# A change to a kernel

A Trainium2 kernel in Tile. Each change is traced through the code before it is run; then its result is given, and at the end why.

## The inputs

From the reference program:

~~~python
kernel_name = 'mk_seq_postln_d1_jaxref_r4_4c2e28'
~~~

The reference program's inputs, by name, type and shape:

~~~text
L0_attn_X: float32 [4, 2048, 256]
L0_attn_Wq: float32 [256, 256]
L0_attn_bq: float32 [256]
L0_attn_Wk: float32 [256, 256]
L0_attn_bk: float32 [256]
L0_attn_Wv: float32 [256, 256]
L0_attn_bv: float32 [256]
L0_ffn_router_w: float32 [256, 16]
L0_ffn_router_bias: float32 [16]
L0_ffn_expert_gate_w: float32 [15, 256, 128]
L0_ffn_expert_up_w: float32 [15, 256, 128]
L0_ffn_expert_down_w: float32 [15, 128, 256]
L0_ffn_conv_w: float32 [128, 256, 3]
L0_ffn_shared_up_w: float32 [256, 128]
L0_ffn_shared_down_w: float32 [128, 256]
~~~

## The kernel

This version passes the check below. Parts that the changes do not touch are left out, as marked.

~~~python
from contextlib import ExitStack
import concourse.bass as bass
import concourse.tile as tile
from concourse import mybir
from concourse.bass import ds
from concourse.masks import make_identity
from concourse._compat import with_exitstack
F32 = mybir.dt.float32
I32 = mybir.dt.int32
U32 = mybir.dt.uint32
AF = mybir.ActivationFunctionType
ALU = mybir.AluOpType
AX = mybir.AxisListType
PSUM = bass.MemoryType.PSUM
DRAM = bass.MemoryType.DRAM
P = 128
B, L, D = 4, 2048, 256
H, HD = 16, 16
BLK = 32
NB = L // BLK
NSEL = 256
NT = B * L
E, NI = 16, 128
TB = 512
NCHUNK = NT // TB
BIG = 1e30
GONE = -3e38
def bcast(ap, n):
    return ap.unsqueeze(len(ap.shape)).to_broadcast([*ap.shape, n])
def rep(ap, n):
    return ap.unsqueeze(1).to_broadcast([ap.shape[0], n, *ap.shape[1:]])
def constants(nc, pool):
# ... lines 33 to 43 stand in the diff
        t = pool.tile([P, 1], I32, tag=f"{name}_i", name=f"{name}_i")
        nc.vector.tensor_scalar(
            t, pi, shift, mask, op0=ALU.logical_shift_right, op1=ALU.bitwise_and
        )
# ... lines 48 to 51 left out
    j64 = bits("j64", 5, 3, 64)
# ... lines 53 to 55 left out
    base = pool.tile([P, 1], F32, tag="base", name="base")
    nc.vector.tensor_tensor(base, b1024, hh4, op=ALU.add)
    nc.vector.tensor_tensor(base, base, j1, op=ALU.add)
    modd = bits("modd", 4, 1, 2.0**-12)
    meven = pool.tile([P, 1], F32, tag="meven", name="meven")
    nc.vector.tensor_scalar(meven, modd, -1.0, 2.0**-12, op0=ALU.mult, op1=ALU.add)
    iota = pool.tile([P, 256], F32, tag="iota", name="iota")
    nc.gpsimd.iota(
        iota, pattern=[[1, 256]], base=0, channel_multiplier=0,
        allow_small_or_imprecise_dtypes=True,
    )
    eps = pool.tile([P, 1], F32, tag="eps", name="eps")
# ... lines 68 to 95 left out
    for a in range(2):
        half = slice(64 * a, 64 * a + 64)
        nc.vector.tensor_copy(
            pick[:, half].rearrange("p (e y x) -> p e y x", x=4, y=8),
            ident.rearrange("p (x a y e) -> p a e y x", x=4, a=2, y=8)[:, a],
        )
        nc.vector.tensor_copy(
            turn.rearrange("p (x a y e) -> p a e y x", x=4, a=2, y=8)[:, a],
# ... lines 104 to 119 stand in the diff
    ident = c["ident"]
    with ExitStack() as st:
        wp = st.enter_context(tc.tile_pool(name="a_w", bufs=1))
        p2 = st.enter_context(tc.tile_pool(name="a_2", bufs=3))
# ... lines 124 to 127 left out
        for i, (w, b) in enumerate(weights):
            wn = wp.tile([P, 2, D], F32, tag=f"wn{i}", name=f"wn{i}")
            nc.scalar.dma_start(out=wn, in_=w.rearrange("(o p) f -> p o f", p=P))
            bt = wp.tile([P, 2], F32, tag=f"bt{i}", name=f"bt{i}")
# ... lines 132 to 142 left out
        for ch in range(NCHUNK):
# ... lines 144 to 155 left out
            for i in range(3):
                for oc in range(2):
# ... lines 158 to 174 left out
                    eng = nc.sync if oc == 0 else nc.scalar
                    eng.dma_start(
                        out=tables[i][ds(ch * 16, 16), ds(oc * P, P), :].rearrange(
                            "n f q -> f n q"
                        ),
                        in_=pj.rearrange("p (n q) -> p n q", q=BLK),
                    )
def select_any(tc, c, sums, nd, keep):
    nc = tc.nc
    ident, iota = c["ident"], c["iota"]
    qsum, ksum, vsum = sums
    with ExitStack() as st:
        p1 = st.enter_context(tc.tile_pool(name="b_1", bufs=1))
# ... lines 188 to 193 stand in the diff
                band_i[half * 64 : half * 64 + 64, :],
                pattern=[[-1, NB]],
                base=0,
                channel_multiplier=1,
# ... lines 198 to 203 left out
        for par, m in enumerate((c["meven"], c["modd"])):
# ... lines 205 to 231 left out
        for b in range(B):
            for oc in range(2):
                for par in range(2):
                    eng = nc.sync if par == 0 else nc.scalar
# ... lines 236 to 245 left out
        at = p1.tile([P, NSEL], U32, tag="at", name="at")
# ... lines 247 to 263 left out
        blk = p1.tile([P, 2, NSEL], F32, tag="blk", name="blk")
# ... lines 265 to 275 left out
        nc.vector.tensor_scalar(
            code[:, 0:2, :], blk, 16.0, c["base"], op0=ALU.mult, op1=ALU.add
        )
        nc.vector.tensor_scalar(code[:, 2, :], qb, c["j64"], None, op0=ALU.add)
# ... lines 280 to 285 left out
            codeT.rearrange("p a t r -> p (a t r)"), code.rearrange("p a s -> p (a s)")
        )
        nc.vector.tensor_copy(keep["rows"], codeT[:, 0:2, :, :])
        nc.vector.tensor_copy(keep["code_f"], codeT[:, 3, :, :])
# ... lines 290 to 296 stand in the diff
        )
        nc.vector.tensor_copy(keep["code_s"], pc[:, 0:256].rearrange("p (t r) -> p t r", r=32))
        pth = psl.tile([P, 512], F32, tag="pl", name="pth")
        nc.tensor.transpose(pth[:, 0:P], top[:, NSEL // 8 - 1, 7:8].to_broadcast([P, P]), ident)
# ... lines 301 to 330 left out
        for g4 in range(8):
# ... lines 332 to 338 left out
            for i in range(4):
                n = 4 * g4 + i
                cc, oc, b = n // 8, (n // 4) % 2, n % 4
# ... lines 342 to 351 left out
def attend_any(tc, c, tables, keep, att):
    nc = tc.nc
    iota = c["iota"]
    rows_of = [t.rearrange("n (h d) q -> (n h) (d q)", d=HD) for t in tables]
    attv = att.rearrange("(b n q) (i j e d) -> b i j e n q d", b=B, n=NB, i=4, j=2, e=2)
    with ExitStack() as st:
        pg = st.enter_context(tc.tile_pool(name="c_g", bufs=3))
        p1 = st.enter_context(tc.tile_pool(name="c_1", bufs=1))
        p2 = st.enter_context(tc.tile_pool(name="c_2", bufs=2))
# ... lines 361 to 421 left out
            s["tiles"].append((sb, vt))
# ... lines 423 to 439 left out
            sb, vt = s["tiles"][tp]
# ... lines 441 to 472 left out
            hot = p1.tile([P, 8, 256], F32, tag="hot", name=f"hot{g}")
# ... lines 474 to 490 left out
            mx = p2.tile([P, 2, 33], F32, tag="mx", name=f"mx{g}")
# ... lines 492 to 558 left out
            s = {"tiles": []}
# ... lines 560 to 572 left out
NOFF = NSEL - NBAND
OT = (4 * NOFF + 31) // 32
# ... lines 575 to 584 left out
def prepare(tc, c, kf, x, weights, dram, nd, keep):
    nc = tc.nc
    ident = c["ident"]
    pe, dve, act, pool, sp = (
        InOrder(tc, e) for e in (nc.tensor, nc.vector, nc.scalar, nc.gpsimd, nc.sync)
    )
    with ExitStack() as st:
        wp = st.enter_context(tc.tile_pool(name="a_w", bufs=1))
        p1 = st.enter_context(tc.tile_pool(name="b_1", bufs=1))
        p2 = st.enter_context(tc.tile_pool(name="a_2", bufs=2))
# ... lines 595 to 598 left out
        pst = st.enter_context(tc.tile_pool(name="b_ps", bufs=1, space=PSUM))
# ... lines 600 to 606 left out
        for ch in range(3):
# ... lines 608 to 693 left out
        for half in range(2):
# ... lines 695 to 705 left out
        sums, qpar = [], []
# ... lines 707 to 711 left out
        off = p1.tile([P, 32, NB], F32, tag="off", name="off")
        lst = p1.tile([P, NB * NB // 2], F32, tag="lst", name="lst")
        R8 = ROUNDS * 8
        NS = OT * 32
# ... lines 716 to 824 left out
            at = p1.tile([P, R8], U32, tag="at", name="at")
# ... lines 826 to 909 left out
            blk = p1.tile([P, 2, NS], F32, tag="blk", name="blk")
# ... lines 911 to 949 left out
            dve.tensor_copy(keep["rows"][:, 0:2], coded[:, 0:2])
# ... lines 951 to 998 left out
        for ch in range(NCHUNK):
# ... lines 1000 to 1023 left out
        for g4 in range(9):
            if g4 < 8:
                lts[g4] = coarse_out(g4)
            ahead(1)
            if g4 > 0:
                coarse_sum(g4 - 1, lts.pop(g4 - 1))
# ... lines 1030 to 1036 stand in the diff
        InOrder(tc, e) for e in (nc.tensor, nc.vector, nc.scalar, nc.gpsimd, nc.sync)
    )
    def matmul(*args, **kw):
        return pe.matmul(*args, start=True, stop=True, **kw)
    rows_of = [dram[n].rearrange("n (h d) q -> (n h) (d q)", d=HD) for n in ("tabq", "tabk", "tabv")]
    NU = L // 256
    NX = L // P + 1
    NX0 = NX // 2 + 1
    GALL = 4 * B
    with ExitStack() as st:
        p1 = st.enter_context(tc.tile_pool(name="c_1", bufs=1))
        p2 = st.enter_context(tc.tile_pool(name="c_2", bufs=2))
        p3 = st.enter_context(tc.tile_pool(name="c_3", bufs=3))
        dp = st.enter_context(tc.tile_pool(name="c_d", bufs=1, space=DRAM))
        ps4 = st.enter_context(tc.tile_pool(name="c_p4", bufs=1, space=PSUM))
        ps2 = st.enter_context(tc.tile_pool(name="c_p2", bufs=1, space=PSUM))
        ps1 = st.enter_context(tc.tile_pool(name="c_p1", bufs=1, space=PSUM))
        NQ = 3
        KW = L + P
        qts, kts = [], []
        for i in range(NQ):
            qts.append(p1.tile([P, L], F32, tag=f"qt{i}", name=f"qt{i}"))
            kts.append(p1.tile([P, KW], F32, tag=f"kt{i}", name=f"kt{i}"))
        scratch = qts[NQ - 1]
        modf, k8, q8, t8 = (scratch[:, 256 * n : 256 * n + 256] for n in range(4))
        pool.iota(
            modf.rearrange("p (n q) -> p n q", q=BLK), pattern=[[1, 8], [0, BLK]], base=0,
            channel_multiplier=0, allow_small_or_imprecise_dtypes=True,
# ... lines 1065 to 1080 left out
        NO = 2
# ... lines 1082 to 1091 left out
        def begin(g):
            groups[g] = {
                "q": qts[g % NQ],
                "k": kts[g % NQ],
                "m": p3.tile([P, 2, 4, 8], F32, tag="m", name=f"m{g}"),
                "ob": p2.tile([P, 16, 4, 17], F32, tag="ob", name=f"ob{g}"),
            }
        def load(g, n):
# ... lines 1100 to 1112 left out
        def load_v(g, n, part):
# ... lines 1114 to 1122 left out
            x0, x1 = w0 + 2 * part, w0 + 2 * part + 2
            if n == 0 and part == 3:
                x1 = NX0
            if x0 == 0:
                pool.memset(v3[0:BLK, 0, :], 0.0)
            if x1 == NX:
                for q in range(1, 4):
                    pool.memset(v3[32 * q : 32 * q + 32, NX - 1 - w0, :], 0.0)
            a, z = max(x0, 1), min(x1, NX - 1)
            sp.dma_start(out=v3[BLK:P, x0 - w0 : z - w0, :], in_=src[0 : P - BLK, x0:z, :])
            sp.dma_start(
                out=v3[0:BLK, a - w0 : x1 - w0, :], in_=src[P - BLK : P, a - 1 : x1 - 1, :]
            )
        def row_max(g, u):
# ... lines 1137 to 1155 stand in the diff
        def lay_max(g, h):
            s = groups[g]
            pt = ps1.tile([P, 512], F32, tag="pt", name=f"pmt{g}_{h}")
            pe.transpose(pt[0:32, 0:P], s["m"][:, h].rearrange("p j w -> p (j w)"), ident)
            mt = p2.tile([32, P], F32, tag="mt", name=f"mt{g}_{h}")
            act.activation(mt, pt[0:32, 0:P], AF.Copy, scale=-1.0)
            for j in range(4):
                row = s["q"][32 * j + KROWS : 32 * j + KROWS + 1, 1024 * h : 1024 * h + 1024]
                sp.dma_start(
                    out=row.rearrange("o (w t) -> o w t", w=8), in_=mt[8 * j : 8 * j + 8, :]
                )
        def scores(g, u):
            s = groups[g]
            pa = ps4.tile([P, 4, 512], F32, tag="pa", name=f"ps{g}_{u}")
# ... lines 1170 to 1218 left out
        tiles = {}
# ... lines 1220 to 1265 left out
                d["pa"] = ps2.tile([P, 2, 8, 2, 32], F32, tag="px", name=f"pS{k}")
# ... lines 1267 to 1349 left out
        def off_scan(g):
            b, i = g // 4, g % 4
            s = groups[g]
            NS = OT * 32
# ... lines 1354 to 1369 left out
        def off_scale(g):
# ... lines 1371 to 1374 left out
            ts = range(OT * i // 4, (OT * i + OT - 1) // 4 + 1)
# ... lines 1376 to 1394 left out
        def off_hot(g, u):
            b, i = g // 4, g % 4
            s = groups[g]
            t0 = OT * i // 4
            if u == 0:
                code = p2.tile([P, 2, 3], F32, tag="codeg", name=f"codeg{g}")
                dve.tensor_scalar(
                    code, keep["code"][:, :, t0 : t0 + 3, b], -256.0 * i, None, op0=ALU.add
                )
                s["code"] = code
                s["hot"] = p1.tile([P, 2, 3, 256], F32, tag="hot", name=f"hot{g}")
                s["off"] = p2.tile([P, 18, 4, 16], F32, tag="oo", name=f"oo{g}")
            dve.tensor_tensor(
                s["hot"][:, u], rep(c["byq"], 3), bcast(s["code"][:, u], 256), op=ALU.is_equal
            )
        def off_sum(g, part):
# ... lines 1411 to 1433 stand in the diff
                dve.tensor_scalar(none, nm, 0.5, -1e9, op0=ALU.is_lt, op1=ALU.mult)
                dve.scalar_tensor_tensor(
                    mx, mx, 0.25, none, op0=ALU.mult, op1=ALU.add
                )
        def store_low(n):
            lv = keep["lw"].rearrange("p (c o b) x -> p b c o x", c=4, o=2)
            for cc in range(4):
                b, o, par = n // 4, n // 2 % 2, n % 2
                dst = dram["low"][b, 2 * o + cc // 2, :, :, 2 * (cc % 2) + par, :]
                sp.dma_start(
                    out=dst.rearrange("c w x -> w c x"),
                    in_=lv[par * 64 : par * 64 + 64, b, cc, o],
# ... lines 1446 to 1496 left out
        def merge_end(g):
# ... lines 1498 to 1501 left out
            for n in range(2):
                half = slice(8 * n, 8 * n + 8)
                sp.dma_start(
                    out=att[b * L : (b + 1) * L, 64 * i : 64 * i + 64].rearrange(
# ... lines 1506 to 1508 left out
                )
        sums = [p1.tile([P, 17, 32], F32, tag=f"o{t}", name=f"o{t}") for t in range(OT)]
        TURN = 2 * NU
        plan = [[] for _ in range(TURN * (GALL + 3))]
# ... lines 1513 to 1522 stand in the diff
        for g in range(GALL + 2):
            z, b, i = TURN * g, g // 4, g % 4
            if g < GALL and i == 0:
                for t in range(OT):
                    k, at = b * OT + t, z + 7 * t
                    put(at, off_scores, k, 0)
                    put(at, fetch, k + NO, 0)
                    put(at + 1, off_v, k)
                    put(at + 1, fetch, k + NO, 1)
                    put(at + 1, off_scores, k, 1)
                    put(at + 2, off_exp, k)
                    put(at + 2, fetch, k + NO, 2)
                    put(at + 3, off_turn, k)
# ... lines 1536 to 1540 left out
                    put(at + 6, off_store, k)
                    put(at + 6, take, k + NO, 1)
            if g < GALL:
                put(z + 11, lay_max, g, 0)
                put(z + TURN + 2, lay_max, g, 1)
                if g + 1 < GALL:
                    for n in range(8):
                        put(z + n + 2, load, g + 1, n)
            if 0 < g <= GALL:
                scan, scale, at = OWN[i]
                put(z + scan, off_pen, g - 1)
                put(z + scan, off_scan, g - 1)
                put(z + scan + 1, off_weights, g - 1)
# ... lines 1554 to 1560 stand in the diff
                        put(z + 2 + 2 * part, load_v, g - 1, 1, part)
            if g < GALL and g % 2 == 0:
                for part in range(4):
                    put(z + 11 + part, load_v, g, 0, part)
            if g > 1:
                put(z + 8, merge_exp, g - 2)
                put(z + 9, merge_weights, g - 2)
                put(z + 11, merge_band, g - 2)
                put(z + 12, merge_end, g - 2)
# ... lines 1570 to 1575 stand in the diff
        for n in range(8):
            load(0, n)
        for k in range(NO):
            blanks(k)
# ... lines 1580 to 1610 left out
def normalise(nc, pool, eps, z, out, name):
# ... lines 1612 to 1617 left out
    nc.scalar.activation(rs, mv[:, :, 1], AF.Sqrt, bias=eps)
    nc.vector.reciprocal(rs, rs)
    for j in range(4):
        nc.vector.tensor_scalar(
            out[:, j, :], z[:, j, :], mv[:, j, 0:1], rs[:, j : j + 1],
# ... lines 1623 to 1629 stand in the diff
MAXT = [(2 * n * TB + NE * (P - 1)) // P for n in SEGS]
TRASH = [n * P for n in MAXT]
def experts(tc, c, x, att, w, xs, out):
    nc = tc.nc
    ident, iota, eps = c["ident"], c["iota"], c["eps"]
    rw, rb, gw, uw, dw, cw, su, sd = w
    pe, dve, act, pool, sp = (
        InOrder(tc, e) for e in (nc.tensor, nc.vector, nc.scalar, nc.gpsimd, nc.sync)
    )
    with ExitStack() as st:
        wp = st.enter_context(tc.tile_pool(name="d_w", bufs=1))
        p1 = st.enter_context(tc.tile_pool(name="d_1", bufs=1))
        dp = st.enter_context(tc.tile_pool(name="d_d", bufs=1, space=DRAM))
        p2 = st.enter_context(tc.tile_pool(name="d_2", bufs=2))
        p3 = st.enter_context(tc.tile_pool(name="d_3", bufs=3))
        p4 = st.enter_context(tc.tile_pool(name="d_4", bufs=4))
        px = st.enter_context(tc.tile_pool(name="d_x", bufs=2))
        pg = st.enter_context(tc.tile_pool(name="d_g", bufs=6))
        ps_m = st.enter_context(tc.tile_pool(name="d_pm", bufs=2, space=PSUM))
        ps_h = st.enter_context(tc.tile_pool(name="d_ph", bufs=2, space=PSUM))
        ps_y = st.enter_context(tc.tile_pool(name="d_py", bufs=2, space=PSUM))
        ys = [dp.tile([TRASH[i], D], F32, tag=f"ys{i}", name=f"ys{i}") for i in range(NSEG)]
        accd = dp.tile([NT, D], F32, tag="accd", name="accd")
        dn = {}
        def load(ch):
            tok = ds(ch * TB, TB)
            d = dn[ch] = {}
            d["x"] = p3.tile([P, 4, D], F32, tag="xt", name=f"dx{ch}")
            sp.dma_start(out=d["x"], in_=x[tok, :].rearrange("(j p) f -> p j f", p=P))
# ... lines 1659 to 1674 stand in the diff
        act.dma_start(out=rbt, in_=rb.unsqueeze(0).to_broadcast([P, E]))
        cwn = wp.tile([P, D, 3], F32, tag="cwn", name="cwn")
        act.dma_start(out=cwn, in_=cw)
        sut = wp.tile([P, 2, NI], F32, tag="sut", name="sut")
        act.dma_start(out=sut, in_=su.rearrange("(k p) i -> p k i", p=P))
        sdt = wp.tile([P, D], F32, tag="sdt", name="sdt")
        act.dma_start(out=sdt, in_=sd)
        load(1)
        ones = wp.tile([P, 512], F32, tag="ones", name="ones")
        dve.memset(ones, 1.0)
        before = wp.tile([P, P], F32, tag="before", name="before")
        pool.memset(before, 1.0)
        pool.affine_select(
            out=before, in_=before, pattern=[[1, P]], compare_op=ALU.is_gt, fill=0.0,
            base=0, channel_multiplier=-1,
        )
        trash = wp.tile([P, 2, max(SEGT)], F32, tag="trash", name="trash")
        pool.iota(
            trash, pattern=[[P, 2], [2 * P, max(SEGT)]], base=0, channel_multiplier=1,
            allow_small_or_imprecise_dtypes=True,
# ... lines 1695 to 1697 left out
        def load_weights(e0):
# ... lines 1699 to 1720 left out
        seg_of = [i for i, n in enumerate(SEGS) for _ in range(n)]
        def begin(i):
            n = SEGT[i]
            def part(pl, tag, dt, k, *dims):
# ... lines 1725 to 1730 left out
            segs.append({
                "x1": part(px, "x1", F32, 1, D).rearrange("p (t f) -> p t f", f=D),
                "hot": part(px, "hot", F32, 2, E).rearrange("p (k e t) -> p k e t", k=2, e=E),
                "cnt": part(px, "cnt", F32, 1, E).rearrange("p (e t) -> p e t", e=E),
                "w": part(p3, "w", F32, 2).rearrange("p (k t) -> p k t", k=2),
                "pos": part(p3, "pos", I32, 2).rearrange("p (k t) -> p k t", k=2),
                "back": part(p3, "back", I32, 2).rearrange("p (k t) -> p k t", k=2),
                "sent": [],
                "of": px.tile([1, max(MAXT)], I32, tag="of", name=f"of{i}"),
            })
        def place_of(ch):
            i = seg_of[ch]
# ... lines 1743 to 1749 stand in the diff
            for j in range(4):
                dve.bn_stats(s[:, j, :], z[:, j, :])
            for j in range(4):
                dve.bn_aggr(mv[:, j, :], s[:, j, :])
            rs = p3.tile([P, 4], F32, tag="ln_rs", name=f"ln_rs{name}")
            act.activation(rs, mv[:, :, 1], AF.Sqrt, bias=eps)
# ... lines 1756 to 1766 left out
        def norm(ch):
            s, j0 = place_of(ch)
# ... lines 1769 to 1786 left out
        def logits(ch):
# ... lines 1788 to 1798 left out
            sc = p2.tile([P, 6, 4], F32, tag="sc", name=f"sc{ch}")
# ... lines 1800 to 1806 left out
        def gate(ch):
            d = dn[ch]
            xT = d["xT"]
            gp = ps_h.tile([P, TB], F32, tag="gp", name=f"gp{ch}")
            up = ps_h.tile([P, TB], F32, tag="up", name=f"up{ch}")
            for i in range(6):
                tap, k = i // 2, i % 2
                pe.matmul(
                    gp, lhsT=cwt[:, k, tap, :], rhs=xT[:, k, tap : tap + TB],
                    start=i == 0, stop=i == 5,
                )
            for k in range(2):
                pe.matmul(
                    up, lhsT=sut[:, k, :], rhs=xT[:, k, 2 : TB + 2], start=k == 0, stop=k == 1
# ... lines 1821 to 1828 stand in the diff
            pr, sc = d["pr"], d["sc"]
            dve.tensor_reduce(sc[:, 1, :], pr, axis=AX.X, op=ALU.add)
            dve.reciprocal(sc[:, 1, :], sc[:, 1, :])
            dve.tensor_tensor(pr, pr, bcast(sc[:, 1, :], E), op=ALU.mult)
            m8 = p2.tile([P, 4, 8], F32, tag="m8", name=f"m8_{ch}")
            i8 = p2.tile([P, 4, 8], U32, tag="i8", name=f"i8_{ch}")
# ... lines 1835 to 1840 stand in the diff
            dve.tensor_scalar(sc[:, 2, :], sc[:, 2, :], 1e-6, None, op0=ALU.add)
            dve.reciprocal(sc[:, 2, :], sc[:, 2, :])
            for i in range(2):
                o = s["hot"][:, i, :, j0 : j0 + 4]
                dve.tensor_tensor(
                    o, bcast(iota[:, 0:E], 4), rep(f2[:, :, i], E), op=ALU.is_equal
                )
                wt = s["w"][:, i, j0 : j0 + 4]
                dve.tensor_tensor(wt, m8[:, :, i], sc[:, 2, :], op=ALU.mult)
                dve.tensor_tensor(sc[:, 3 + i, :], wt, o[:, NE, :], op=ALU.mult)
                dve.tensor_tensor(wt, wt, sc[:, 3 + i, :], op=ALU.subtract)
            dve.tensor_tensor(sc[:, 5, :], sc[:, 3, :], sc[:, 4, :], op=ALU.add)
            dve.tensor_tensor(
                s["cnt"][:, :, j0 : j0 + 4],
                s["hot"][:, 0, :, j0 : j0 + 4],
# ... lines 1856 to 1883 stand in the diff
            cnt = s["cnt"].rearrange("p e t -> p (e t)")
            pa = ps_m.tile([P, TB], F32, tag="pm", name=f"pla{i}")
            pe.matmul(pa[:, 0:n], lhsT=before, rhs=cnt, start=True, stop=True)
            pb = ps_m.tile([P, TB], F32, tag="pm", name=f"plb{i}")
# ... lines 1888 to 1893 left out
            end, start, tiles, tend, adj = (sm[:, q, :] for q in range(5))
# ... lines 1895 to 1909 left out
            for k in range(2):
                hot = s["hot"][:, k]
# ... lines 1912 to 1930 left out
            dve.tensor_copy(s["of"][:, 0:mt], tf)
# ... lines 1932 to 1947 left out
        tiles = {}
# ... lines 1949 to 1972 left out
        def inner(i, t):
            d = tiles[i, t]
# ... lines 1975 to 1979 left out
            gu = ps_h.tile([P, TB], F32, tag="gp" if t % 2 else "up", name=f"gu{i}_{t}")
            for k in range(2):
                pe.matmul(
                    gu[:, 0 : 2 * NI], lhsT=d["xT"][:, k, :],
                    rhs=guw[:, ds(e, 1), k, :].rearrange("p o i -> p (o i)"),
                    start=k == 0, stop=k == 1,
# ... lines 1986 to 1993 stand in the diff
            pm = ps_m.tile([P, TB], F32, tag="pm", name=f"hT{i}_{t}")
            pe.transpose(pm[:, 0:P], d["h"], ident)
            hT = p3.tile([NI, P], F32, tag="hT", name=f"shT{i}_{t}")
            dve.tensor_copy(hT, pm[:, 0:P])
            d["hT"] = hT
        both = {}
        def outer(i, t):
            d = tiles.pop((i, t))
            py = ps_y.tile([P, 2, D], F32, tag="py", name=f"sy{i}_{t}")
            pe.matmul(
                py[:, 0, :], lhsT=d["hT"],
                rhs=dwt[:, ds(d["e"], 1), :].rearrange("p o f -> p (o f)"),
                start=True, stop=True,
            )
            if t % 2 == 0:
                both[i] = p3.tile([P, 2, D], F32, tag="sy", name=f"ysb{i}_{t}")
            act.copy(both[i][:, t % 2], py[:, 0, :])
            if t % 2 == 1:
                sp.dma_start(
                    out=ys[i][(t - 1) * P : (t + 1) * P, :].rearrange("(j p) f -> p j f", p=P),
                    in_=both[i],
                )
        fn = {}
        def final_load(ch):
            fn[ch] = {"got": []}
            acc = fn[ch]["acc"] = p3.tile([P, 4, D], F32, tag="acc", name=f"facc{ch}")
            sp.dma_start(
                out=acc, in_=accd[ds(ch * TB, TB), :].rearrange("(j p) f -> p j f", p=P)
            )
        def final_gather(ch, j):
            s, j0 = place_of(ch)
            for k in range(2):
                y = pg.tile([P, D], F32, tag=f"y{k}", name=f"y{ch}_{j}_{k}")
                pool.indirect_dma_start(
                    out=y, out_offset=None, in_=ys[seg_of[ch]],
                    in_offset=bass.IndirectOffsetOnAxis(
                        ap=s["back"][:, k, j0 + j : j0 + j + 1], axis=0
                    ),
                )
                fn[ch]["got"].append(y)
        def final_sum(ch, j):
            s, j0 = place_of(ch)
            acc, got = fn[ch]["acc"], fn[ch]["got"]
            for k in range(2):
                dve.scalar_tensor_tensor(
                    acc[:, j, :], got[2 * j + k], s["w"][:, k, j0 + j : j0 + j + 1],
                    acc[:, j, :], op0=ALU.mult, op1=ALU.add,
                )
        def final_stats(ch):
            fn[ch]["ln"] = stats(fn[ch]["acc"], f"b{ch}")
        def final_norm(ch):
            d = fn.pop(ch)
            ot = p3.tile([P, 4, D], F32, tag="at", name=f"dot{ch}")
            scale(d["acc"], ot, *d["ln"])
# ... lines 2048 to 2081 stand in the diff
                for j in range(4):
# ... lines 2083 to 2115 stand in the diff
                turn_h(*tile_at(n - 2))
@with_exitstack
def kernel_body(ctx: ExitStack, tc, x, wq, bq, wk, bk, wv, bv, *rest):
    *moe, out = rest
    nc = tc.nc
    xf = x.flatten_outer_dims()
    of = out.flatten_outer_dims()
    cpool = ctx.enter_context(tc.tile_pool(name="const", bufs=1))
    dpool = ctx.enter_context(tc.tile_pool(name="dram", bufs=1, space=DRAM))
    c = constants(nc, cpool)
    att = dpool.tile([NT, D], F32, tag="att", name="att")
    xs = [
# ... lines 2128 to 2132 left out
    dram = {
        "qT": dpool.tile([D, NT], F32, tag="qT", name="qT"),
        "kT": dpool.tile([D, NT], F32, tag="kT", name="kT"),
        "tabq": dpool.tile([B * NB, D, BLK], F32, tag="tabq", name="tabq"),
        "tabk": dpool.tile([B * NB, D, BLK], F32, tag="tabk", name="tabk"),
        "tabv": dpool.tile([B * NB, D, BLK], F32, tag="tabv", name="tabv"),
# ... lines 2139 to 2142 left out
    with tc.tile_pool(name="keepf", bufs=1) as kf:
        keep = {
            "rows": kf.tile([P, 3, OT, B], I32, tag="rows", name="rows"),
            "code": kf.tile([P, 2, OT, B], F32, tag="codes", name="codes"),
            "pen": kf.tile([P, 2, OT * 32], F32, tag="pens", name="pens"),
# ... lines 2148 to 2160 stand in the diff
                tables = [
                    dpool.tile([B * NB, D, BLK], F32, tag=f"tab{n}", name=f"tab{n}_any")
                    for n in "rst"
                ]
                keep = {}
# ... lines 2166 to 2174 left out
                ):
                    keep[name] = kp.tile(shape, dt, tag=name, name=name)
                with tc.tile_pool(name="sums", bufs=1) as sp:
                    sums = [
                        sp.tile([P, 2, B * NB], F32, tag=f"sum{n}", name=f"sum{n}") for n in "qkv"
                    ]
# ... lines 2181 to 2186 stand in the diff
    "L0_ffn_router_w", "L0_ffn_router_bias", "L0_ffn_expert_gate_w", "L0_ffn_expert_up_w",
    "L0_ffn_expert_down_w", "L0_ffn_conv_w", "L0_ffn_shared_up_w", "L0_ffn_shared_down_w",
]
_OUTS = [((B, L, D), "float32")]
def kernel(**inputs):
# ... lines 2192 to 2197 left out
    arrays, args = {}, []
    for name in _INS:
        a = _np.ascontiguousarray(inputs[name])
        arrays[f"in_{name}_dram"] = a
        args.append(
            nc.dram_tensor(
# ... lines 2204 to 2206 left out
    for i, (shape, dtype) in enumerate(_OUTS):
        dt = _mybir.dt.from_np(_np.dtype(dtype))
        args.append(nc.dram_tensor(f"out_{i}_dram", shape, dt, kind="ExternalOutput").ap())
# ... lines 2210 to 2213 left out
~~~

## The check

Each version is built for the chip and then run in the instruction-level simulator with its race detector on. The run must end, and the outputs must be finite and agree with the reference within bounds. A version can fail by a data race, a semaphore race, a deadlock, NaN or inf, wrong values, a read of memory that it has not written, or a refusal by the build. The simulator fills memory that was never written with NaN and refuses most reads of bytes that still belong to an earlier tile. Tile gives a tile its slot at its first write; tiles of one tag take their slots in the order in which the code first writes them, while other ready work may be reordered; a deadlock over slots is found when the kernel is built.

## Change 1, to the kernel above

~~~diff
--- before.py
+++ after.py
@@ -33,11 +33,6 @@
     c = {}
     ident = pool.tile([P, P], F32, tag="ident", name="ident")
     make_identity(nc, ident)
-    perm = pool.tile([P, P], F32, tag="perm", name="perm")
-    nc.vector.tensor_copy(
-        perm.rearrange("p (x y j) -> p x y j", x=4, y=8),
-        ident.rearrange("p (j y x) -> p x y j", j=4, y=8),
-    )
     pi = pool.tile([P, 1], I32, tag="pi", name="pi")
     nc.gpsimd.iota(pi, pattern=[[0, 1]], base=0, channel_multiplier=1)
     def bits(name, shift, mask, mul):
@@ -104,16 +99,17 @@
             ident[:, half].rearrange("p (e y x) -> p e y x", x=4, y=8),
         )
     byq = pool.tile([P, 256], F32, tag="byq", name="byq")
-    nc.gpsimd.iota(
-        byq.rearrange("p (c j w) -> p c j w", c=4, j=4),
-        pattern=[[1, 4], [64, 4], [4, 16]], base=0, channel_multiplier=0,
-        allow_small_or_imprecise_dtypes=True,
-    )
+    for h in range(2):
+        nc.gpsimd.iota(
+            byq[:, 128 * h : 128 * h + 128].rearrange("p (c j w) -> p c j w", c=4, j=2),
+            pattern=[[1, 4], [64, 2], [4, 16]], base=128 * h, channel_multiplier=0,
+            allow_small_or_imprecise_dtypes=True,
+        )
     c.update(
         one=one, half1=half1, base4=base4, kres=kres, qnext=qnext, qlast=qlast, qmask=qmask, krow=krow, kedge=kedge,
         qrow=qrow, pick=pick, turn=turn, byq=byq, i256=i256,
     )
-    c.update(ident=ident, perm=perm, j64=j64, base=base, modd=modd, meven=meven, iota=iota, eps=eps)
+    c.update(ident=ident, j64=j64, base=base, modd=modd, meven=meven, iota=iota, eps=eps)
     return c
 def project_any(tc, c, x, weights, tables, sums):
     nc = tc.nc
@@ -188,6 +184,11 @@
         p2 = st.enter_context(tc.tile_pool(name="b_2", bufs=2))
         pst = st.enter_context(tc.tile_pool(name="b_ps", bufs=1, space=PSUM))
         psl = st.enter_context(tc.tile_pool(name="b_pl", bufs=2, space=PSUM))
+        perm = p1.tile([P, P], F32, tag="perm", name="perm")
+        nc.vector.tensor_copy(
+            perm.rearrange("p (x y j) -> p x y j", x=4, y=8),
+            ident.rearrange("p (j y x) -> p x y j", j=4, y=8),
+        )
         band_i = p1.tile([P, NB], I32, tag="band_i", name="band_i")
         for half in range(2):
             nc.gpsimd.iota(
@@ -290,7 +291,7 @@
         pc = psl.tile([P, 512], F32, tag="pl", name="pc")
         nc.tensor.matmul(
             pc[:, 0:256],
-            lhsT=c["perm"],
+            lhsT=perm,
             rhs=codeT[:, 2, :, :].rearrange("p t r -> p (t r)"),
             start=True,
             stop=True,
@@ -1030,7 +1031,7 @@
         ahead(4)
         turned_codes()
         ahead(len(work))
-def attend(tc, c, dram, keep, att):
+def attend(tc, c, dram, keep, att, fills):
     nc = tc.nc
     ident = c["ident"]
     pe, dve, act, pool, sp = (
@@ -1137,19 +1138,19 @@
             s = groups[g]
             pa = ps4.tile([P, 4, 512], F32, tag="pa", name=f"pm{g}_{u}")
             for w in range(2):
-                for n in range(4):
+                for n in range(2):
                     for j in range(4):
-                        cc = (n + j) % 4
-                        blk = 8 * u + 4 * w + cc
+                        cc = (n + j) % 2
+                        t0 = 256 * u + 128 * w + 64 * cc
                         rows = slice(32 * j, 32 * j + KROWS)
                         matmul(
-                            pa[32 * cc : 32 * cc + 32, j, 96 * w : 96 * w + 96],
-                            lhsT=s["q"][rows, BLK * blk : BLK * blk + BLK],
-                            rhs=s["k"][rows, BLK * blk : BLK * blk + 96],
+                            pa[64 * cc : 64 * cc + 64, j, P * w : P * w + P],
+                            lhsT=s["q"][rows, t0 : t0 + 64],
+                            rhs=s["k"][rows, t0 : t0 + P],
                         )
             dve.tensor_reduce(
                 s["m"][:, u // 4, :, 2 * (u % 4) : 2 * (u % 4) + 2],
-                pa[:, :, 0:192].rearrange("p j (w k) -> p j w k", k=96),
+                pa[:, :, 0:256].rearrange("p j (w k) -> p j w k", k=P),
                 axis=AX.X,
                 op=ALU.max,
             )
@@ -1411,23 +1412,31 @@
             b, i = g // 4, g % 4
             s = groups[g]
             ts = range(OT * i // 4, (OT * i + OT - 1) // 4 + 1)
-            d0, d1 = (16, 18) if part == 0 else (4 * part - 4, 4 * part)
+            h, d0 = part % 2, 9 if part < 2 else 0
             ph = ps1.tile([P, 512], F32, tag="pt", name=f"ph{g}_{part}")
-            for d in range(d0, d1):
+            n = 32 * min(9, 17 - d0)
+            for k, t in enumerate(ts):
+                pe.matmul(
+                    ph[:, 0:n],
+                    lhsT=s["hot"][:, 0, k, P * h : P * h + P],
+                    rhs=sums[t][:, d0 : d0 + n // 32, :].rearrange("p d q -> p (d q)"),
+                    start=k == 0,
+                    stop=k == 2,
+                )
+            if d0:
                 for k, t in enumerate(ts):
-                    for cc in range(4):
-                        pe.matmul(
-                            ph[32 * cc : 32 * cc + 32, 64 * (d - d0) : 64 * (d - d0) + 64],
-                            lhsT=sums[t][:, d, :] if d < 17 else s["mx"][:, k, 0, :],
-                            rhs=s["hot"][:, d // 17, k, 64 * cc : 64 * cc + 64],
-                            start=k == 0,
-                            stop=k == 2,
-                        )
-            n = 64 * (d1 - d0)
-            act.copy(
-                s["off"][:, d0:d1].rearrange("p d j w -> p (d j w)"), ph[:, 0:n]
-            )
-            if part == 0:
+                    pe.matmul(
+                        ph[:, n : n + 32],
+                        lhsT=s["hot"][:, 1, k, P * h : P * h + P],
+                        rhs=s["mx"][:, k, 0, :],
+                        start=k == 0,
+                        stop=k == 2,
+                    )
+            dve.transpose(
+                s["off"][:, d0 : d0 + 9, 2 * h : 2 * h + 2].rearrange("p d j w -> p d (j w)"),
+                ph[:, 0:288].rearrange("p (d q) -> p d q", q=32),
+            )
+            if part == 1:
                 none = p2.tile([P, 64], F32, tag="none", name=f"none{g}")
                 nm = s["off"][:, 16].rearrange("p j w -> p (j w)")
                 mx = s["off"][:, 17].rearrange("p j w -> p (j w)")
@@ -1513,10 +1522,10 @@
         def put(slot, f, *args):
             plan[slot].append((f, args))
         OWN = {
-            0: (0, 3, (6, 9, 10, 13, 17)),
-            1: (4, 7, (11, 14, 15, 18, 22)),
-            2: (2, 5, (9, 12, 13, 16, 20)),
-            3: (0, 3, (7, 10, 11, 14, 15)),
+            0: (0, 3, (6, 9, 10, 13)),
+            1: (4, 7, (11, 14, 15, 18)),
+            2: (2, 5, (9, 12, 13, 16)),
+            3: (0, 3, (7, 10, 11, 14)),
         }
         for n in range(4 * B):
             put(n, store_low, n)
@@ -1554,7 +1563,7 @@
                 put(z + scale, off_scale, g - 1)
                 put(z + at[0] - 2, off_hot, g - 1, 0)
                 put(z + at[0] - 1, off_hot, g - 1, 1)
-                for part in range(5):
+                for part in range(4):
                     put(z + at[part], off_sum, g - 1, part)
                 if g % 2 == 1:
                     for part in range(4):
@@ -1570,6 +1579,8 @@
             if 0 < g <= GALL:
                 for cc in range(4):
                     put(z + 13 + cc, load_low, g - 1, cc)
+        for n, f in enumerate(fills):
+            put(TURN * GALL + 6 + n, f, sp)
         lists = {}
         begin(0)
         patterns(0)
@@ -1623,7 +1634,7 @@
             op0=ALU.subtract, op1=ALU.mult,
         )
 NE = E - 1
-SEGS = (3, 5, 5, 3)
+SEGS = (3, 4, 5, 4)
 NSEG = len(SEGS)
 CH0 = [sum(SEGS[:i]) for i in range(NSEG)]
 SEGT = [n * TB // P for n in SEGS]
@@ -1659,16 +1670,6 @@
             d["a"] = p3.tile([P, 4, D], F32, tag="at", name=f"da{ch}")
             sp.dma_start(out=d["a"], in_=att[tok, :].rearrange("(j p) f -> p j f", p=P))
         load(0)
-        zero = wp.tile([P, 1, D], F32, tag="zero", name="zero")
-        pool.memset(zero, 0.0)
-        def fill(i):
-            rows = xs[i][0 : TRASH[i], :].rearrange("(p n) f -> p n f", p=P)
-            for t0 in range(0, MAXT[i], 10):
-                n = min(10, MAXT[i] - t0)
-                pool.dma_start(
-                    out=rows[:, t0 : t0 + n], in_=zero.to_broadcast([P, n, D])
-                )
-        fill(0)
         rwt = wp.tile([P, 2, E], F32, tag="rwt", name="rwt")
         act.dma_start(out=rwt, in_=rw.rearrange("(k p) e -> p k e", p=P))
         rbt = wp.tile([P, E], F32, tag="rbt", name="rbt")
@@ -1743,7 +1744,7 @@
             return segs[i], 4 * (ch - CH0[i])
         def add(ch):
             d = dn[ch]
-            pool.tensor_tensor(d["x"], d["x"], d["a"], op=ALU.add)
+            (pool if ch else dve).tensor_tensor(d["x"], d["x"], d["a"], op=ALU.add)
         def stats(z, name):
             s = p3.tile([P, 4, 6], F32, tag="ln_st", name=f"ln_st{name}")
             mv = p3.tile([P, 4, 2], F32, tag="ln_mv", name=f"ln_mv{name}")
@@ -1821,8 +1822,7 @@
                 )
             sg = p2.tile([P, TB], F32, tag="sg", name=f"sg{ch}")
             act.activation(sg, gp, AF.Silu)
-            dve.tensor_tensor(sg, sg, up, op=ALU.mult)
-            d["h"] = sg
+            d["h"], d["up"] = sg, up
         def route(ch):
             s, j0 = place_of(ch)
             d = dn[ch]
@@ -1835,6 +1835,12 @@
             for j in range(4):
                 dve.max(out=m8[:, j, :], in_=pr[:, j, :])
                 dve.max_index(i8[:, j, :], m8[:, j, :], pr[:, j, :])
+            d["m8"], d["i8"] = m8, i8
+            dve.tensor_tensor(d["h"], d["h"], d["up"], op=ALU.mult)
+        def route_end(ch):
+            s, j0 = place_of(ch)
+            d = dn[ch]
+            m8, i8, sc = d["m8"], d["i8"], d["sc"]
             f2 = p2.tile([P, 4, 2], F32, tag="f2", name=f"f2_{ch}")
             dve.tensor_copy(f2, i8[:, :, 0:2])
             dve.tensor_tensor(sc[:, 2, :], m8[:, :, 0], m8[:, :, 1], op=ALU.add)
@@ -1856,28 +1862,31 @@
                 s["hot"][:, 1, :, j0 : j0 + 4],
                 op=ALU.add,
             )
-        def down(ch):
+        def residual(ch):
             d = dn[ch]
-            x1, share, h = d["x1"], d["sc"][:, 5, :], d["h"]
-            acc = p3.tile([P, 4, D], F32, tag="acc", name=f"acc{ch}")
+            x1, share = d["x1"], d["sc"][:, 5, :]
+            acc = d["acc"] = p3.tile([P, 4, D], F32, tag="acc", name=f"acc{ch}")
             for j in range(4):
                 dve.scalar_tensor_tensor(
                     acc[:, j, :], x1[:, j, :], share[:, j : j + 1], x1[:, j, :],
                     op0=ALU.mult, op1=ALU.add,
                 )
-            for half in range(2):
-                py = ps_y.tile([P, 2, D], F32, tag="py", name=f"py{ch}_{half}")
-                for jj in range(2):
-                    j = 2 * half + jj
-                    pe.matmul(
-                        py[:, jj, :], lhsT=h[:, j * P : j * P + P], rhs=sdt,
-                        start=True, stop=True,
-                    )
-                a2 = acc[:, 2 * half : 2 * half + 2, :]
-                dve.tensor_tensor(a2, a2, py, op=ALU.add)
-            act.dma_start(
-                out=accd[ds(ch * TB, TB), :].rearrange("(j p) f -> p j f", p=P), in_=acc
-            )
+        def down(ch, half):
+            d = dn[ch]
+            h, acc = d["h"], d["acc"]
+            py = ps_y.tile([P, 2, D], F32, tag="py", name=f"py{ch}_{half}")
+            for jj in range(2):
+                j = 2 * half + jj
+                pe.matmul(
+                    py[:, jj, :], lhsT=h[:, j * P : j * P + P], rhs=sdt,
+                    start=True, stop=True,
+                )
+            a2 = acc[:, 2 * half : 2 * half + 2, :]
+            dve.tensor_tensor(a2, a2, py, op=ALU.add)
+            if half == 1:
+                act.dma_start(
+                    out=accd[ds(ch * TB, TB), :].rearrange("(j p) f -> p j f", p=P), in_=acc
+                )
         def place(i):
             s, nt, mt = segs[i], SEGT[i], MAXT[i]
             n = E * nt
@@ -1986,8 +1995,11 @@
                 )
             sg = p3.tile([P, NI], F32, tag="ssg", name=f"ssg{i}_{t}")
             act.activation(sg, gu[:, 0:NI], AF.Silu)
+            d["sg"], d["gu"] = sg, gu
+        def inner_end(i, t):
+            d = tiles[i, t]
             h = p3.tile([P, NI], F32, tag="sh", name=f"sh{i}_{t}")
-            dve.tensor_tensor(h, sg, gu[:, NI : 2 * NI], op=ALU.mult)
+            dve.tensor_tensor(h, d.pop("sg"), d.pop("gu")[:, NI : 2 * NI], op=ALU.mult)
             d["h"] = h
         def turn_h(i, t):
             d = tiles[i, t]
@@ -2048,34 +2060,42 @@
             act.dma_start(
                 out=out[ds(ch * TB, TB), :].rearrange("(j p) f -> p j f", p=P), in_=ot
             )
-        LEAD = 5 * SEGS[0] + 12
+        LEAD = 27
         order = [(i, t) for i in range(NSEG) for t in range(MAXT[i])]
-        first_of = [LEAD + sum(MAXT[:i]) for i in range(NSEG)]
+        end = LEAD + len(order)
+        DENSE = ((0, 4, 8), (12, 18, 28, 34), (66, 70, 74, 78, 82), (112, 117, 122, 127))
+        FINAL = (
+            (68, 75, 82), (113, 121, 143, 151), (168, 176, 184, 192, 200),
+            tuple(end + 4 + 4 * n for n in range(4)),
+        )
         plan = {}
         def put(slot, f, *args):
-            plan.setdefault(slot, []).append((f, args))
-        def put_dense(i, at, every):
-            put(max(at - 5, 0), begin, i)
-            for n in range(SEGS[i]):
-                ch, z = CH0[i] + n, at + every * n
+            plan.setdefault(max(slot, 0), []).append((f, args))
+        for n in range(3):
+            put(5 + 3 * n, load_weights, 5 * n)
+        for i in range(NSEG):
+            put(DENSE[i][0] - 5, begin, i)
+            for n, z in enumerate(DENSE[i]):
+                ch = CH0[i] + n
                 if ch > 1:
-                    put(max(z - 5, 0), load, ch)
-                put(z - 1 if ch else z, add, ch)
+                    put(z - 5, load, ch)
+                put(z - 1, add, ch)
                 put(z, norm_stats, ch)
                 put(z + 1, norm, ch)
                 put(z + 2, turn_x, ch)
                 put(z + 3, logits, ch)
-                put(z + 3, gate, ch)
+                put(z + 4, gate, ch)
                 put(z + 4, route, ch)
-                put(z + 5, down, ch)
-            z = at + every * (SEGS[i] - 1) + 6
+                put(z + 5, route_end, ch)
+                put(z + 6, residual, ch)
+                put(z + 7, down, ch, 0)
+                put(z + 8, down, ch, 1)
+            z = DENSE[i][-1] + 6
             put(z, place, i)
             for t in range(SEGT[i]):
                 put(z + 1 + t // 2, scatter, i, t)
-            return z
-        def put_final(i, at, every):
-            for n in range(SEGS[i]):
-                ch, z = CH0[i] + n, at + every * n
+            for n, z in enumerate(FINAL[i]):
+                ch = CH0[i] + n
                 put(z, final_load, ch)
                 for j in range(4):
                     put(z + j, final_gather, ch, j)
@@ -2083,33 +2103,20 @@
                     put(z + j + 5, final_sum, ch, j)
                 put(z + 9, final_stats, ch)
                 put(z + 10, final_norm, ch)
-        put_dense(0, 0, 3)
-        for n in range(3):
-            put(4 + 2 * n, load_weights, 5 * n)
-        for i in range(NSEG):
-            z, m = first_of[i], MAXT[i]
-            if i + 1 < NSEG:
-                put(z - 4 if i else LEAD - 14, fill, i + 1)
-            if i > 0:
-                put_final(i - 1, z + 6, (m - 18) // SEGS[i - 1])
-            if i == 0:
-                put_dense(1, 3 * SEGS[0] + 2, 6)
-            elif i + 1 < NSEG:
-                put_dense(i + 1, z + 2, (m - 24) // SEGS[i + 1])
-        end = LEAD + len(order)
-        put_final(NSEG - 1, end + 4, 4)
-        for slot in range(max(max(plan), end + 4) + 1):
+        for slot in range(max(max(plan), end + 5) + 1):
             n = slot - LEAD
             def tile_at(k):
                 return order[k] if 0 <= k < len(order) else None
             if tile_at(n + 6) and (n + 6) % 2 == 0:
                 rows(*tile_at(n + 6))
+            if tile_at(n - 4):
+                outer(*tile_at(n - 4))
             if tile_at(n):
                 inner(*tile_at(n))
             for f, args in plan.get(slot, ()):
                 f(*args)
-            if tile_at(n - 3):
-                outer(*tile_at(n - 3))
+            if tile_at(n):
+                inner_end(*tile_at(n))
             if tile_at(n + 2):
                 turn(*tile_at(n + 2))
             if tile_at(n - 2):
@@ -2148,13 +2155,26 @@
             "flag": kf.tile([1, 1], I32, tag="flag", name="flag"),
             "lw": kf.tile([P, 32, 18], F32, tag="lw", name="lw"),
         }
+        zero = kf.tile([P, 1, 64], F32, tag="zero", name="zero")
+        nc.gpsimd.memset(zero, 0.0)
+        def fill(rows, n):
+            return lambda eng: eng.dma_start(
+                out=rows.rearrange("p n (k f) -> p (n k) f", f=64),
+                in_=zero.to_broadcast([P, n * (D // 64), 64]),
+            )
+        fills = []
+        for i in range(NSEG):
+            rows = xs[i][0 : TRASH[i], :].rearrange("(p n) f -> p n f", p=P)
+            for t0 in range(0, MAXT[i], 10):
+                n = min(10, MAXT[i] - t0)
+                fills.append(fill(rows[:, t0 : t0 + n], n))
         prepare(tc, c, kf, xf, weights, dram, nd, keep)
         flag = nc.values_load(
             keep["flag"], min_val=0, max_val=1,
             skip_runtime_bounds_check_because="the result of a comparison",
         )
         with tc.If(flag == 1) as arms:
-            attend(tc, c, dram, keep, att)
+            attend(tc, c, dram, keep, att, fills)
         with arms.Else():
             with ExitStack() as st:
                 kp = st.enter_context(tc.tile_pool(name="keep", bufs=1))
@@ -2181,6 +2201,8 @@
                     project_any(tc, c, xf, weights, tables, sums)
                     select_any(tc, c, sums, nd, keep)
                 attend_any(tc, c, tables, keep, att)
+                for f in fills:
+                    f(nc.sync)
     experts(tc, c, xf, att, moe, xs, of)
 _INS = [
     "L0_attn_X", "L0_attn_Wq", "L0_attn_bq", "L0_attn_Wk", "L0_attn_bk", "L0_attn_Wv", "L0_attn_bv",
~~~

### Trace

1. The diff by hunk.
- `perm` moves from the constants to `select_any`'s `b_1` pool.
- `byq` is filled by two iotas of 128 columns each.
- `attend` takes `fills`.
- `row_max` uses 64-query by 128-key matmuls into `pa`.
- `off_sum` swaps matmul operands and evacuates `ph` with `dve.transpose`, in four parts. `OWN` loses one entry per row.
- The fills of `xs` move from `experts` to the `sp` queue in `attend`, or to `nc.sync` in the Else arm. `zero` moves to `kf`.
- `SEGS` becomes (3, 4, 5, 4).
- `route`, `down` and `inner` are split. `outer` runs at n-4, ahead of the plan. `DENSE` and `FINAL` become explicit slot tables.

2. `perm`: its only printed reader is the matmul for `pc`, which now names the local tile. `ident` is bound earlier in `select_any`, and the copy precedes the matmul. Other uses of `c["perm"]` in left-out lines cannot be seen.

3. `row_max`: does it run past the key tile? The last trip is u=7, w=1, cc=1: t0 = 1792+128+64 = 1984, and keys end at 2112. KW is 2176, and the old code also ended at 63*32+96 = 2112. Partition 64cc+q is token 64cc+q of its group of 128, the same place as 32cc+q before. Each j owns one 512-float bank of `pa`, so the four row tiles never share a bank here; the Trainium skill's PSUM page says that different row tiles cannot access the same bank at the same time. The two cc outputs use disjoint quadrants. The max now covers a superset of each block's 96 keys; it is negated into a query row by `lay_max`, a softmax offset. The reduce reads 0:256, all written by w=0 and w=1. Closed.

4. `off_sum` layout. Half h of `byq` has position c*32+j*16+w holding 128h+c+64j+4w. The old layout had c*64+j*16+w holding c+64j+4w; j=2h+j' gives the same values. With `hot` as lhsT, ph row is 32c+(j w) and column is (d q). A 32x32 block transpose gives partition 32c+q and column (j w), the old result.
- Part 0: h=0, d0=9, n=256; `sums` 9:17 plus `mx` at 256:288, nine blocks into d 9..17.
- Part 1: h=1, the same d. Parts 2 and 3: d0=0, n=288, d 0..8.

The second group's start clears bits of a bank whose first group is complete, and data stays. 288 floats fit one bank. DVE may read PSUM, and its transpose is 32x32 blocks.

5. Is `off[:, 16]` complete when `none` is formed? Part 0 writes j 0:2 and part 1 writes j 2:4; `none` is under `part == 1`. `hot[:, 1]` is made at at[0]-1, before part 0. For i=1 the last part is at 18, slot 2 of the next turn, before the next `off_hot` at 7 and `off_scale` at 5. Closed.

6. Fills. MAXT = (1024n+1905)//128 gives 38, 46, 54, 46. Fill counts are 4+5+6+5 = 20, at plan slots 262 to 281 of 304. The source [P,1,64] broadcasts to n*4 rows of 64; the destination merges n and k at stride 64. Both arms write `xs` before `experts`, and `zero` is memset before the If. Coverage is 0:TRASH as before. Closed.

7. Scatter against `rows`. Segments' first tiles are at slots 27, 65, 111, 165, and end = 211. `rows` leads by 6: 21, 59, 105, 159. Scatters end at 15+5=20, 41+7=48, 89+9=98, 134+7=141. All precede.

8. Buffer lifetimes. `gu` is read by `inner_end` in its own slot, while `gate` adds one `gp` and one `up`, the latter read by `route` in that slot: two live per tag, two buffers. `hT` lives from k+2 to the start of k+4: fewer than three. `sh` has three live before `turn_h`, bufs 3. `acc` at slot 76 holds finals 68–78 and 75–85 and the dense tile 76–78: three of three from a free pool. `sc` lives z+3 to z+6, and the next starts at z+7. `w`/`back` of segment 0 end near 91, before segment 3 begins at 107. No cyclic wait appears.

9. Does every `final_gather` follow the stores to its `ys[i]`? `outer` for tile k runs at slot k+31, and the pair is stored when t is odd.
- Segment 0: last tile k=37, slot 68; FINAL starts at 68, and `outer` precedes the plan. Fine.
- Segment 1: last tile k=83, slot 114; FINAL starts at 113.
- Segment 2: last tile k=137, slot 168; FINAL starts at 168. Fine.
- Segment 3: last tile k=183, slot 214; FINAL starts at 215. Fine.

At slot 113, n=86 and `outer` handles k=82, t=44, which is even: no store. So `final_gather(3, 0)` reads `ys[1]` with only tiles 0..43 stored. Rows 5632..5887 are written at slot 114, after the gather in program order. Tile makes the later store wait for the gather (write after read), so there is no race, but those rows are unwritten at the read.

10. Can an index reach those rows? Routed entries of segment 1 number at most 4096, and the tiles used are the sum of rounded-up counts; 44 full tiles are exceeded only with near-worst padding. Entries of expert NE carry weight zero (`wt` minus `sc[:, 3 + i]`) and go to trash positions, while `ys` has only TRASH rows, so `back` must be brought inside for them. The lines computing `back` are left out. An index clamped to the last row would land at 5887, unwritten; an index set to an early row would be harmless. The old schedule started at first_of+6, after its last `outer`, so either form passed there.

11. Remaining places: `add(0)` at slot 0 follows `load(0)` and precedes `norm_stats`. `route_end` at z+5 precedes `residual` at z+6 and `place` at z+6. `final_load` reads `accd`, written by `down` half 1 many slots earlier. These close.

12. Weighing: the layout changes and fills close. The one open fault is the gather at slot 113, one slot ahead of the store of `ys[1]`'s last pair; 68 and 168 sit exactly on the bound and 113 is under it. Whether an index reaches those rows rests on left-out lines, so the forecast leans only slightly to a read of unwritten DRAM, which would carry NaN into `acc` even under zero weight.

Verdict before the run: it reads memory that it has not written, or goes out of bounds (chance of passing: 45 in 100).

### Result

The version produced NaN or inf.

~~~text
NonfiniteError: ys1_43418 has 2304 nan elements, 7.03125% of the runs that the gather moves
~~~

## Trying a fix

Step 9 found it: `final_gather(3, 0)` at slot 113 precedes the last pair's store into `ys[1]`, the message's `ys1_43418`. Its 2304 NaN elements are nine rows of 256, 7.03125% of the 128 gathered. The gather must follow slot 114's `outer`; the other `FINAL` starts already do.

~~~diff
--- before.py
+++ after.py
@@ -2066,5 +2066,5 @@
         DENSE = ((0, 4, 8), (12, 18, 28, 34), (66, 70, 74, 78, 82), (112, 117, 122, 127))
         FINAL = (
-            (68, 75, 82), (113, 121, 143, 151), (168, 176, 184, 192, 200),
+            (68, 75, 82), (114, 121, 143, 151), (168, 176, 184, 192, 200),
             tuple(end + 4 + 4 * n for n in range(4)),
         )
~~~

At slot 114 `outer` stores the last pair before the plan gathers it, as at 68 and 168. The new risk is `acc`: at slot 123 two finals and one dense tile are live, three of three, the pattern already met at slot 76. The gap of 7 to 121 equals segment 0's, so the six `y` buffers suffice. A later fault that the NaN hid remains possible, but the counts favour a pass. Chance of passing: 88 in 100.

The patched version passed the check.

The run confirms that starting chunk 3 at slot 114 clears the read, and the simulator and its race detector found nothing further; the patched version was not run on a chip. The patch cures the fault and adds no order beyond need: 114 is the earliest slot that works. The starts 68 and 168 need no mending. The other hunks passed only together.

## Why change 1 failed

The rule comes from the printed check: the simulator fills never-written memory with NaN. Tile orders accesses as the code writes them, so a gather that the plan issues before a store reads first, and the store then waits for it.

Before the change the margin was wide: the finals began at `z + 6`, while the last `outer` of the earlier segment ran at z + 2. The change moves that `outer` to z + 3, with z = 111 for segment 2, and fixes the start at 113, which is z + 2.

Likely the indices of weight-zero entries of expert NE point into the last tiles, about 128/16 = 8 per gather; the lines forming `back` are left out.

A chip would read stale DRAM. Under zero weight, finite leftovers vanish and NaN or inf would not; not run.

The trace in hindsight. Step 9 decided it, and its recount of slots, tile counts and chunk numbers agrees with both runs. Its claim that 68 and 168 are sound by program order holds too: the patched version keeps both and passes. Step 10 left open whether indices reach the unwritten rows, resting on the left-out lines of `back`; the failing run settles that some do, and fits weight-zero entries held at the end. The read of unwritten DRAM that step 12 leaned to is the outcome; the NaN is reported at the gather itself, so its onward route through `acc` is not shown. Step 8's count of three live `acc` tiles at slot 76 also bears on the patched version, which meets the same count at slot 123 and passes.

To carry over. When a schedule of gathers is rewritten as explicit slot numbers, compute the slot of the last store to the rows that each gather's indices can reach, counting stores batched over pairs and the order of the calls inside a slot, and check every first gather against it. Rows with zero weight count too, since they still carry NaN.
